# A change to a kernel

A Trainium2 kernel in raw Bass. Each change is traced through the code before it is run; then its result is given, and at the end why.

## The inputs

From the reference program:

~~~python
kernel_name = 'mk_gnn_resnorm_d2_gnn_r64_06a3cc'
~~~

The reference program's inputs, by name, type and shape:

~~~text
x: float32 [100000, 128]
src: int32 [25000]
dst: int32 [25000]
L0_gnn_W_msg: float32 [256, 128]
L0_gnn_b_msg: float32 [128]
L0_gnn_W_upd: float32 [256, 128]
L0_gnn_b_upd: float32 [128]
L1_gnn_W: float32 [128, 128]
L1_gnn_att_src: float32 [1, 4, 32]
L1_gnn_att_dst: float32 [1, 4, 32]
~~~

## The kernel

This version passes the check below. Parts that the changes do not touch are left out, as marked.

~~~python
from contextlib import ExitStack
import numpy as np
import concourse.bass as bass
from concourse import mybir
F32, BF16, F16, I32 = mybir.dt.float32, mybir.dt.bfloat16, mybir.dt.float16, mybir.dt.int32
ALU = mybir.AluOpType
ACT = mybir.ActivationFunctionType
AX = mybir.AxisListType
P = 128
EPS = 1e-5
ROOT_EPS = EPS ** 0.5
SLOPE = 0.2
BIG = 1e30
# ... lines 14 to 20 stand in the diff
SOFT_EXP = 18
SOFT_EXP2 = 20
# ... lines 23 to 25 left out
def build(nc, x, src, dst, w_msg, b_msg, w_upd, b_upd, w_att, att_src, att_dst, out, y_rows, src_rows, node_rows, h_rows, src_cols,
          late_rows, late_idx):
    N, D = x.shape
    E = src.shape[0]
    H, HD = att_src.shape[1], att_src.shape[2]
    T = -(-E // P)
    ST = 4
    NV = T // ST
    J = 4
    GROUP = P * J
# ... lines 36 to 51 stand in the diff
    x_main = x[0:FULL * GROUP, :].rearrange("(n p j) d -> n p (j d)", p=P, j=J)
    x_tail = x[FULL * GROUP:N, :].rearrange("(p j) d -> p (j d)", j=J)
    out_main = out[0:FULL * GROUP, :].rearrange("(n p j) d -> n p (j d)", p=P, j=J)
    out_tail = out[FULL * GROUP:N, :].rearrange("(p j) d -> p (j d)", j=J)
    with ExitStack() as ctx:
        def sb(name, shape, dt=F32):
            return ctx.enter_context(nc.sbuf_tensor(name, shape, dt))
        def sem(name):
            return ctx.enter_context(nc.semaphore(name))
        def sems(name, n):
            return [sem(f"{name}{k}") for k in range(n)]
        bank = ctx.enter_context(nc.psum_tensor("bank", [P, 8, 512], F32))
        rows = sb("rows", [P, T, D])
        src_i = sb("src_i", [P, T], I32)
        q_i = sb("q_i", [P, T], I32)
        place, counted, code, miss = sb("place", [P, 16]), sb("counted", [P, 16]), sb("code", [P, 8]), sb("miss", [P, 8])
        late_i, groups_due = sb("late_i", [P, LT], I32), sb("groups_due", [P, 1], I32)
        due = sb("due", [P, 1], I32)
        due_f = sb("due_f", [P, 1])
        next_first = sb("next_first", [P, 1], I32)
# ... lines 72 to 76 left out
        dst_inner = sb("dst_inner", [P, T], I32)
        first_end = sb("first_end", [P, T])
        first_at = sb("first_at", [P, 1], I32)
        first_write = sb("first_write", [P, 1], I32)
        first_base = sb("first_base", [P, 1], I32)
# ... lines 82 to 94 left out
        dst_i, dst_read, dst_write, iota_i = [hE[:, k, :].bitcast(I32) for k in range(4)]
# ... lines 96 to 115 left out
        x_in = sb("x_in", [P, 4, J * D])
        x_t = sb("x_t", [P, 2, J * D])
        out_st = sb("out_st", [P, 4, J * D])
# ... lines 119 to 125 stand in the diff
        ring = sb("ring", [P, 4, ST * D])
        e_t = sb("e_t", [P, 2, ST * D])
        delta = sb("delta", [P, 2, ST * D])
        y_src = delta
        y_e = sb("y_e", [P, 2, ST * D])
# ... lines 131 to 143 left out
        first_x1, first_h, first_sum, first_out = [y_e[:, 1, k * D:(k + 1) * D] for k in range(4)]
        first_self = x1_t[:, 0:D]
        scratch = out_st[:, :, :].rearrange("p k (j d) -> p (k j) d", d=D)
# ... lines 147 to 152 left out
        part = y_e[:, 0, :]
# ... lines 154 to 159 left out
        att_loaded = sem("att_loaded")
        pool_const = sem("pool_const")
        keys_made, look_pe, look_ready, src_cols_saved = sem("keys_made"), sem("look_pe"), sem("look_ready"), sem("src_cols_saved")
        src_b_landed, ge_made, look_made, found = sems("src_b_landed", 4), sem("ge_made"), sem("look_made"), sem("found")
# ... lines 164 to 166 left out
        x_loaded, out_stored = sems("x_loaded", 4), sems("out_stored", 4)
        xt_made, xt_ready, yz_made = sem("xt_made"), sem("xt_ready"), sem("yz_made")
        stats_done, q_made, s_made, out_ready = sem("stats_done"), sem("q_made"), sem("s_made"), sem("out_ready")
        root_done, ms_made, root_o_done = sem("root_done"), sem("ms_made"), sem("root_o_done")
        src_landed, src_saved, scanned = sems("src_landed", 4), sems("src_saved", 2), sem("scanned")
        a1_made, at_ready, a2_made, ysrc_made = sem("a1_made"), sem("at_ready"), sem("a2_made"), sem("ysrc_made")
        carry_made, carry_ready, carry_done = sem("carry_made"), sem("carry_ready"), sem("carry_done")
        dst_landed = sems("dst_landed", 4)
# ... lines 175 to 178 left out
        y_stored, node_stored = sems("y_stored", 2), sems("node_stored", 2)
        h_kept, h_stored = sem("h_kept"), sem("h_stored")
        late_idx_saved, late_idx_loaded = sem("late_idx_saved"), sem("late_idx_loaded")
        late_saved, late_loaded, late_scattered = sem("late_saved"), sem("late_loaded"), sem("late_scattered")
        due_made, h_loaded, first_h_landed, tail_carried = (sem("due_made"), sems("h_loaded", 4), sem("first_h_landed"),
                                                            sem("tail_carried"))
        ys_loaded, ds_landed = sems("ys_loaded", 4), sems("ds_landed", 4)
        sq2_done, c3_made, yt_ready, c4_made = sem("sq2_done"), sem("c3_made"), sem("yt_ready"), sem("c4_made")
        r2_made, h2_made = sem("r2_made"), sem("h2_made")
        alpha_made, soft_dve, soft_pe, soft_act = sem("alpha_made"), sem("soft_dve"), sem("soft_pe"), sem("soft_act")
        weighted, summed = sem("weighted"), sem("summed")
        sums_stored = sems("sums_stored", 2)
        first_x1_landed, first_sum_landed = sem("first_x1_landed"), sem("first_sum_landed")
        first_self_made, first_total, first_chain = sem("first_self_made"), sem("first_total"), sem("first_chain")
        first_root_done, first_fin, first_scattered = sem("first_root_done"), sem("first_fin"), sem("first_scattered")
        node_loaded = sems("node_loaded", 4)
        parts_made, total_made, moments, norm_ready, fin_made = (sem("parts_made"), sem("total_made"), sem("moments"),
# ... lines 196 to 198 left out
        out_scattered = sem("out_scattered")
        XT_BANK, YZ_BANK = 0, 2
# ... lines 201 to 210 stand in the diff
            n, u, k = g
            return (n - 1, u - 1, 3) if k == 0 else (n - 1, u, k - 1)
        def parts_of(g):
            return TAIL if isinstance(g[0], int) and g[0] == NG - 1 else P
        def prior(g):
            return None if g[0] == 0 else before(g)
        def fills(v):
            return v // 2 + 1
        def src_buf(u):
            k = u % 4
            return src_b2[:, k, :] if k < 2 else y_e[:, 1, (k - 2) * 2 * P:(k - 1) * 2 * P]
# ... lines 222 to 231 stand in the diff
            sp.dma_start(w_top, w_msg[0:D, :]).then_inc(w_loaded, 16)
            sp.dma_start(w_bot, w_msg[D:2 * D, :]).then_inc(w_loaded, 16)
# ... lines 234 to 238 left out
            with nc.allow_non_contiguous_dma(reason="attention vectors as columns, 512 B each"):
                sp.dma_start(att_col[:, 0:1], att_src.rearrange("o h (c u) -> (o h c) u", u=1)).then_inc(att_loaded, 16)
                sp.dma_start(att_col[:, 1:2], att_dst.rearrange("o h (c u) -> (o h c) u", u=1)).then_inc(att_loaded, 16)
# ... lines 242 to 248 left out
            with nc.allow_non_contiguous_dma(reason="the first destination of each partition"):
                sp.dma_start(next_first[0:P - 1, :], dst[T:P * T - T + 1 + 0:T].rearrange("(p t) -> p t", t=1)
                             ).then_inc(dst_loaded, 16)
            def load_x(g):
                n, u, k = g
                if not isinstance(n, int) or n >= 4:
                    sp.wait_ge(xt_made, n - 3)
                if isinstance(n, int) and n == NG - 1:
                    sp.dma_start(x_in[0:TAIL, k, :], x_tail).then_inc(x_loaded[k], 16)
                elif isinstance(n, int):
                    sp.dma_start(x_in[:, k, :], x_main[n]).then_inc(x_loaded[k], 16)
                else:
                    sp.dma_start(x_in[:, k, :], x_main[bass.ds(n, 1)].rearrange("a p f -> (a p) f")
                                 ).then_inc(x_loaded[k], 16)
            def store_out(g):
                n, u, k = g
                sp.wait_ge(out_ready, 2 * n + 2)
                if isinstance(n, int) and n == NG - 1:
                    sp.dma_start(out_tail, out_st[0:TAIL, k, :]).then_inc(out_stored[k], 16)
                elif isinstance(n, int):
                    sp.dma_start(out_main[n], out_st[:, k, :]).then_inc(out_stored[k], 16)
                else:
                    sp.dma_start(out_main[bass.ds(n, 1)].rearrange("a p f -> (a p) f"), out_st[:, k, :]
                                 ).then_inc(out_stored[k], 16)
            def ahead(g, by=3):
                n, u, k = g
                if isinstance(n, int) and n + by >= NG:
                    return None
                return (n + by, u + (k + by) // 4, (k + by) % 4)
            def dense(g):
                if ahead(g) is not None:
                    load_x(ahead(g))
                if prior(g) is not None:
                    store_out(prior(g))
            def load_src(u):
                atleast(sp, ge_made, u - 3)
                if u == 0:
                    sp.wait_ge(src_cols_saved, 32)
                sp.dma_start(src_buf(u), src_cols[2 * u:2 * u + 2, :].rearrange("(a t) p -> a (t p)", a=1
                                                                                ).to_broadcast([P, 2 * P])
                             ).then_inc(src_b_landed[u % 4], 16)
            def step_a(v, i, s, g, first):
                if v == 4:
# ... lines 292 to 298 stand in the diff
                sp.wait_ge(ysrc_made, v + 1)
                sp.dma_start(step_cols(src_rows, v), y_src[:, s % 2, :]).then_inc(src_saved[s % 2], 16)
            for k in range(3):
                load_x((k, 0, k))
            over_steps(0, step_a)
            sp.wait_ge(late_idx_saved, 16)
            sp.dma_start(late_i[0:LP, :], late_idx.rearrange("q t -> (q t)").rearrange("(p i) -> p i", i=LT)
                         ).then_inc(late_idx_loaded, 16)
            def store_node(v, i, s):
                sp.wait_ge(x1_made, v + 1)
                sp.dma_start(node_rows[:, bass.ds(v * ST * D, ST * D)], node[:, s % 2, :]).then_inc(node_stored[s % 2], 16)
            def store_y(v, s):
                sp.wait_ge(y_made, v + 1)
                sp.dma_start(y_rows[:, bass.ds(v * ST * D, ST * D)], y_e[:, s % 2, :]).then_inc(y_stored[s % 2], 16)
# ... lines 313 to 315 left out
            def step_b(v, i, s, g, first):
                dense(g)
                if v >= 2:
                    store_h(v - 2)
                if not first:
                    store_y(v - 1, (s + 1) % 2)
                    store_node(v - 1, None, (s + 1) % 2)
            over_steps(B0, step_b)
# ... lines 324 to 326 left out
            def load_ys(v):
                atleast(sp, c3_made, v - 3)
                atleast(sp, sq2_done, v - 3)
                sp.dma_start(ring[:, v % 4, :], src_rows[:, bass.ds(v * ST * D, ST * D)]).then_inc(ys_loaded[v % 4], 16)
# ... lines 331 to 336 left out
            sp.wait_ge(y_stored[0], 16 * (NV // 2 + 1))
# ... lines 338 to 351 stand in the diff
            sp.wait_ge(c3_made, NV)
# ... lines 353 to 358 left out
                sp.dma_start(h_buf(v), step_cols(h_rows, v)).then_inc(h_loaded[v % 4], 16)
            def store_sums(v):
                sp.wait_ge(summed, v * ST + ST)
                sp.dma_start(step_cols(src_rows, v), rows[:, v * ST:(v + 1) * ST, :].rearrange("p a d -> p (a d)")
                             ).then_inc(sums_stored[v % 2], 16)
            def store_late(v):
                sp.wait_ge(fin_made, v + 1)
                sp.dma_start(step_cols(late_rows, v), rows[EARLY:P, v * ST:(v + 1) * ST, :].rearrange("p a d -> p (a d)")
# ... lines 367 to 393 stand in the diff
            pool.memset(dst_i, SENT)
# ... lines 395 to 414 left out
            def gather(table, idx, t, dest, landed):
                pool.indirect_dma_start(dest, None, table, bass.IndirectOffsetOnAxis(ap=idx[:, t:t + 1], axis=0)
# ... lines 417 to 440 left out
            for v in range(NV):
# ... lines 442 to 444 left out
                for j in range(ST):
                    t = v * ST + j
                    pool.indirect_dma_start(tile_of(ring, k, j), None, y_rows.rearrange("p (t d) -> (p t) d", d=D),
                                            bass.IndirectOffsetOnAxis(ap=q_i[:, t:t + 1], axis=0),
                                            bounds_check=P * T - 1, oob_is_err=False).then_inc(ds_landed[k], 16)
# ... lines 450 to 452 left out
            pool.wait_ge(ge_made, NU)
            for dest, table, landed in ((first_x1, node_rows, first_x1_landed), (first_h, h_rows, first_h_landed)):
                pool.indirect_dma_start(dest, None, table.rearrange("p (t d) -> (p t) d", d=D),
                                        bass.IndirectOffsetOnAxis(ap=first_at[:, :], axis=0)).then_inc(landed, 16)
            pool.wait_ge(due_made, 1)
            stores_due = pool.value_load(groups_due[EARLY - 1:EARLY, 0:1], min_val=16, max_val=16 * (NG // 4))
            for k in range(4):
                pool.wait_ge(out_stored[k], stores_due)
            pool.tensor_tensor(due_f[:, :], ident[:, 0:1], ident[:, 0:1], ALU.subtract)
            for v in range(NV):
                if v == NV - 1:
                    pool.wait_ge(sums_stored[0], 16 * (NV // 2 + 1))
                    pool.wait_ge(sums_stored[1], 16 * (NV // 2))
                    pool.indirect_dma_start(first_sum, None, src_rows.rearrange("p (t d) -> (p t) d", d=D),
# ... lines 467 to 479 stand in the diff
                for i in range(4 * k, min(4 * k + 4, LT)):
                    pool.indirect_dma_start(out[:, :], bass.IndirectOffsetOnAxis(ap=late_i[0:LP, i:i + 1], axis=0),
                                            late_buf(k)[0:LP, (i % 4) * D:(i % 4 + 1) * D], None, bounds_check=N - 1,
                                            oob_is_err=False).then_inc(late_scattered, 16)
            pool.wait_ge(first_fin, 1)
            pool.indirect_dma_start(out[:, :], bass.IndirectOffsetOnAxis(ap=first_write[:, :], axis=0), first_out, None,
                                    bounds_check=N - 1, oob_is_err=False).then_inc(first_scattered, 16)
            pool.wait_ge(out_scattered, 16 * T)
            pool.wait_ge(late_scattered, 16 * LT)
            pool.wait_ge(first_scattered, 16)
        @block.tensor
        def _(pe):
# ... lines 492 to 511 left out
            def transpose_x(g):
                n, u, k = g
                parts = parts_of(g)
                pe.wait_ge(x_loaded[k], 16 * (u + 1))
                atleast(pe, xt_ready, n)
                for j in range(J):
                    mm = pe.transpose(bank[:, XT_BANK, j * P:j * P + parts], x_in[0:parts, k, j * D:(j + 1) * D],
                                      ident[0:parts, 0:parts])
                mm.then_inc(xt_made, 1)
            def make_yz(g):
                n, u, k = g
                parts = parts_of(g)
                pe.wait_ge(xt_ready, n + 1)
                for half in range(2):
                    atleast(pe, out_ready, 2 * n + half - 1)
                    b = YZ_BANK + half
                    pe.matmul(bank[0:parts, b, :], ones_b[:, 0:parts], bias_yz[:, :], start=True, stop=True)
                    for j in range(2):
                        r = (2 * half + j) * P
                        mm = pe.matmul(bank[0:parts, b, j * 256:j * 256 + 256], x_t[:, k % 2, r:r + parts], w_yz[:, :],
                                       start=False, stop=True, skip_group_check=True)
                    mm.then_inc(yz_made, 1)
# ... lines 534 to 562 left out
            def look_bank(u):
                return (6 if u < A_NU else 4) + u % 2
            def look_up(u):
# ... lines 566 to 569 left out
                if u == A_NU:
# ... lines 571 to 578 left out
            def step_a(v, i, s, g, first):
                transpose_x(g)
                if prior(g) is not None:
                    make_yz(prior(g))
                a2(v, s)
                look_setup(v)
                if 0 <= v - A_LOOK < A_NU:
# ... lines 586 to 589 left out
            over_steps(0, step_a)
# ... lines 591 to 596 left out
            def e2(v, s):
                pe.wait_ge(et_ready, v + 1)
                atleast(pe, y_made, v)
                if v == 0:
                    pe.wait_ge(found, A_NU)
# ... lines 602 to 619 left out
            def step_b(v, i, s, g, first):
                transpose_x(g)
                make_yz(prior(g))
                e2(v, s)
                if not first:
# ... lines 625 to 627 left out
                if not first:
# ... lines 629 to 633 left out
            pe.matmul(bank[:, 5, 0:D], carry_from[:, :], rows[:, T - 1, :], start=True, stop=True)
            pe.matmul(bank[:, 5, D:D + 1], carry_from[:, :], deg[:, T - 1:T], start=True, stop=True).then_inc(carry_made, 1)
            over_steps(B0, step_b)
# ... lines 637 to 645 left out
            def c4(v, k):
# ... lines 647 to 650 left out
                for j in range(ST):
# ... lines 652 to 658 stand in the diff
                if A_NU + 2 * v < NU:
                    look_up(A_NU + 2 * v)
# ... lines 661 to 671 stand in the diff
            soft_matmul(SOFT_MAX, ones_f[:, :], rest, bank[:, 1, :])
# ... lines 673 to 679 left out
            def total_terms(v, s):
                pe.wait_ge(parts_made, v + 1)
                pe.matmul(bank[:, 4 + s, :], ident[:, :], self_term[:, v % 2, :], start=False, stop=False)
# ... lines 683 to 698 stand in the diff
            pe.matmul(bank[:, 1, 0:D], ident[:, :], first_self, start=False, stop=False)
# ... lines 700 to 702 left out
        def _(act):
            def mean_square(out1, in_, squares_to):
                return nc.scalar.activation(squares_to, in_, ACT.Square, scale=float(D) ** -0.5, accum_out=out1)
            def dense_stats(g):
                n, u, k = g
                parts = parts_of(g)
                for half in range(2):
                    act.wait_ge(yz_made, 2 * n + half + 1)
                    for j in range(2):
                        last = mean_square(q_z[0:parts, half, j:j + 1], bank[0:parts, YZ_BANK + half, j * 256:j * 256 + 256],
                                           squares[0:parts, half, j, :])
                    last.then_inc(stats_done, 1)
                    act.wait_ge(stats_done, 2 * n + half + 1)
                    atleast(act, s_made, 2 * n + half - 1)
                    nc.scalar.activation(root_z[0:parts, half, :], q_z[0:parts, half, :], ACT.Sqrt,
                                         bias=eps_col[0:parts, 1:2]).then_inc(root_done, 1)
# ... lines 719 to 726 left out
            def step_a(v, i, s, g, first):
                if prior(g) is not None:
                    dense_stats(prior(g))
# ... lines 730 to 733 left out
            over_steps(0, step_a)
# ... lines 735 to 744 left out
            def edge_squares(v, rows_of, used, done):
# ... lines 746 to 749 left out
                act.wait_ge(ms_made, v + 1 if done is sq_done else v + 1 + NV)
                nc.scalar.activation(root_e[:, :], ms_e[:, :], ACT.Sqrt, bias=eps_col[:, 1:2]).then_inc(done, 1)
# ... lines 752 to 758 left out
            def step_b(v, i, s, g, first):
                if v >= 2:
                    keep_h(v - 2)
                dense_stats(prior(g))
                if not first:
                    keep_e3(v - 1)
                act.wait_ge(y_made, v + 1)
                edge_squares(v, y_e[:, s % 2, :], r_made, sq_done)
# ... lines 767 to 769 left out
            over_steps(B0, step_b)
# ... lines 771 to 773 left out
            def keep_c3(v, k):
# ... lines 775 to 792 stand in the diff
                act.wait_ge(xt_made, n + 1)
                act.wait_ge(yz_made, 2 * n - 2)
                src4 = bank[:, XT_BANK, :].rearrange("p (j r) -> p j r", j=J)[:, :, 0:parts]
                dst4 = x_t[:, k % 2, :].rearrange("p (j r) -> p j r", j=J)[:, :, 0:parts]
                nc.scalar.copy(dst4, src4).then_inc(xt_ready, 1)
            def root(v, s):
                act.wait_ge(mv_made, v + 1)
                atleast(act, rstd_made, v - 1)
                nc.scalar.activation(root_o[:, s % 2, :], mv[:, s % 2, :, 1], ACT.Sqrt, bias=eps_col[:, 0:1]
                                     ).then_inc(root_o_done, 1)
            def finish(v):
                act.wait_ge(norm_ready, v + 1)
                act.wait_ge(sums_stored[v % 2], 16 * (v // 2 + 1))
                if v < NV - 1:
                    act.wait_ge(summed, v * ST + ST + 1)
                else:
                    act.wait_ge(tail_carried, 1)
                for j in range(ST):
# ... lines 811 to 831 stand in the diff
            nc.scalar.activation(first_mv[:, 2:3], first_mv[:, 1:2], ACT.Sqrt, bias=eps_col[:, 0:1]).then_inc(first_root_done, 1)
            act.wait_ge(first_chain, 7)
            nc.scalar.activation(first_out, bank[:, 1, 0:D], ACT.Identity, bias=first_mv[:, 4:5], scale=first_mv[:, 3:4]
                                 ).then_inc(first_fin, 1)
        @block.vector
        def _(dve):
            v_ = nc.vector
            chain = {"setup": 0, "masks": 0, "soft": 0, "first": 0}
# ... lines 840 to 847 left out
            def make_masks():
# ... lines 849 to 851 left out
                v_.memset(eps_col[:, 0:1], EPS)
                v_.memset(eps_col[:, 1:2], EPS * EPS)
# ... lines 854 to 862 left out
                v_.tensor_scalar(dst_read, dst_i, float(N - 1), None, ALU.min)
# ... lines 864 to 867 left out
                mask_step(v_.scalar_tensor_tensor(dst_write, not_last[:, :], float(2 * N), dst_i, ALU.mult, ALU.add))
                v_.tensor_scalar(groups_due[:, :], due[:, :], 16.0, 16.0, ALU.mult, ALU.add).then_inc(due_made, 1)
                v_.tensor_tensor(key_h, key_h, is_last[:, :], ALU.mult)
                v_.scalar_tensor_tensor(dst_inner[:, :], in_first[:, :], float(2 * N), dst_write, ALU.mult, ALU.add)
# ... lines 872 to 875 left out
                mask_step(v_.tensor_scalar(first_n[:, 1:2], first_n[:, 1:2], float(-2 * N), float(2 * N), ALU.mult, ALU.add))
# ... lines 877 to 880 left out
                dve.wait_ge(masks_made, 1)
# ... lines 882 to 892 stand in the diff
                dve.wait_ge(setup_pe, 3)
# ... lines 894 to 923 left out
                for bias, blocks in ((bias_yz, (0, 1)), (bias_y, (0, 0)), (bias_c, (2, 2))):
                    for c, m in enumerate(blocks):
                        last = v_.tensor_copy(bias[:, :].rearrange("p (a c) -> p a c", a=2)[:, :, c * D:(c + 1) * D],
# ... lines 927 to 929 left out
            def keep_xt(g):
                n, u, k = g
                parts = parts_of(g)
                dve.wait_ge(xt_made, n + 1)
                atleast(dve, yz_made, 2 * n - 2)
                src4 = bank[:, XT_BANK, :].rearrange("p (j r) -> p j r", j=J)[:, :, 0:parts]
                dst4 = x_t[:, k % 2, :].rearrange("p (j r) -> p j r", j=J)[:, :, 0:parts]
                v_.tensor_copy(dst4, src4).then_inc(xt_ready, 1)
            def finish_dense(g):
                for half in range(2):
                    finish_half(g, half)
            def finish_half(g, half):
                n, u, k = g
                parts = parts_of(g)
                m = 2 * n + half + 1
                if half == 0:
                    atleast(dve, out_stored[k], 16 * u)
                dve.wait_ge(root_done, m)
                v_.reciprocal(s_z[0:parts, half, :], root_z[0:parts, half, :]).then_inc(s_made, 1)
                dve.wait_ge(s_made, m)
                z2 = bank[0:parts, YZ_BANK + half, :].rearrange("p (j c) -> p j c", j=2)[:, :, D:2 * D]
                s2 = s_z[0:parts, half, :].rearrange("p (j u) -> p j u", u=1).to_broadcast([parts, 2, D])
                o2 = out_st[0:parts, k, half * 2 * D:(half + 1) * 2 * D].rearrange("p (j d) -> p j d", j=2)
                v_.tensor_tensor(o2, z2, s2, ALU.mult).then_inc(out_ready, 1)
            def scan_tile(v, s, j):
                t = v * ST + j
                got = bank[:, 5, j * D:(j + 1) * D]
                if isinstance(t, int) and t == 0:
                    v_.tensor_copy(rows[:, 0, :], got).then_inc(scanned, 1)
                    return
                dve.wait_ge(scanned, t)
                v_.scalar_tensor_tensor(rows[:, bass.ds(t, 1), :].rearrange("p a d -> p (a d)"),
                                        rows[:, bass.ds(t - 1, 1), :].rearrange("p a d -> p (a d)"),
                                        same[:, bass.ds(t, 1)], got, ALU.mult, ALU.add).then_inc(scanned, 1)
# ... lines 964 to 986 left out
            def find(u):
                b = (6 if u < A_NU else 4) + u % 2
# ... lines 989 to 1008 left out
            def step_a(v, i, s, g, first):
                keep_xt(g)
                if prior(g) is not None:
                    finish_dense(prior(g))
# ... lines 1013 to 1017 left out
                if 0 <= u + 1 < A_NU:
                    reached(u + 1)
                if 0 <= u - 1 < A_NU:
# ... lines 1021 to 1024 left out
            over_steps(0, step_a)
# ... lines 1026 to 1031 left out
            def col(buf, t):
                return buf[:, bass.ds(t, 1)]
            def row(t):
                return rows[:, bass.ds(t, 1), :].rearrange("p a d -> p (a d)")
            def make_sums(v, i, s):
                k = 0
                atleast(dve, y_made, v)
                for j in range(ST):
                    t = v * ST + j
                    last = v_.scalar_tensor_tensor(delta[:, k, j * D:(j + 1) * D], carry_row[:, :], col(in_first, t), row(t),
                                                   ALU.mult, ALU.add)
                last.then_inc(sums_made, 1)
            def make_delta(v, s):
# ... lines 1045 to 1056 left out
                v_.tensor_tensor(y_e[:, k, :], delta[:, 0, :], bank[:, 6, :], ALU.add).then_inc(y_made, 1)
            def make_x1(v, k, stored):
# ... lines 1059 to 1063 left out
                for j in range(ST):
                    c = slice(j * D, (j + 1) * D)
                    last = v_.tensor_scalar(node[:, k, c], y_e[:, k, c], r_e[:, j:j + 1], None, ALU.mult)
# ... lines 1067 to 1070 left out
                                 bank[:, 4:6, 0:2 * HB].rearrange("p b (j c) -> p c b j", c=HB)[:, D:HB, :, :], 1.0, None, ALU.mult
                                 ).then_inc(a_kept, 1)
# ... lines 1073 to 1082 stand in the diff
                make_delta(v, s)
            dve.wait_ge(src_saved[0], 16 * (NV // 2 + 1))
            dve.wait_ge(src_saved[1], 16 * (NV // 2))
            over_steps(B0, step_b)
# ... lines 1087 to 1107 left out
            def spread_terms():
# ... lines 1109 to 1111 left out
                assert chain["soft"] == SOFT_BACK1
# ... lines 1113 to 1127 left out
            def keep_h2(v, k):
# ... lines 1129 to 1133 left out
                for b in range(2):
                    last = v_.tensor_tensor(edge_a[:, :, bass.ds(v * ST + 2 * b, 2)],
# ... lines 1136 to 1139 left out
            def alpha_add(v):
                now = bass.ds(v * ST, ST)
                dve.wait_ge(h2_made, v + 1)
                v_.tensor_tensor(hD[:, :, now], edge_a[:, :, now], hA[:, :, now], ALU.add).then_inc(alpha_made, 1)
            def alpha_leaky(v):
                now = bass.ds(v * ST, ST)
                dve.wait_ge(alpha_made, 3 * v + 1)
                v_.scalar_tensor_tensor(hD[:, :, now], hD[:, :, now], SLOPE, hD[:, :, now], ALU.mult, ALU.max
                                        ).then_inc(alpha_made, 1)
            def alpha_max(v):
# ... lines 1150 to 1156 stand in the diff
                    reached(u0 + 1)
                if v >= 2:
                    alpha_add(v - 2)
                keep_xt(g)
                if not first:
                    make_r2(v - 1)
                if v >= 2:
                    alpha_leaky(v - 2)
                if u0 < NU:
                    find(u0)
                    if u0 + 2 < NU:
                        reached(u0 + 2)
# ... lines 1169 to 1174 stand in the diff
                    keep_h2(v - 1, (s + 1) % 2)
                if u0 < NU:
                    find(u0 + 1)
                    if u0 + 3 < NU:
# ... lines 1179 to 1185 stand in the diff
                alpha_add(v)
                alpha_leaky(v)
# ... lines 1188 to 1194 left out
            soft(last, wait=False)
            assert chain["soft"] == SOFT_MAX
# ... lines 1197 to 1202 stand in the diff
            soft(v_.tensor_reduce(carry4[:, :], part.rearrange("p (h q) -> p h q", h=H), AX.X, ALU.max))
            for h in range(H):
# ... lines 1205 to 1208 left out
            assert chain["soft"] == SOFT_BACK2
# ... lines 1210 to 1214 left out
            assert chain["soft"] == SOFT_EXP
            soft(v_.tensor_tensor(heads(hC), heads(hC), heads(hA), ALU.subtract))
            soft(v_.tensor_scalar(heads(hC), heads(hC), 0.0, None, ALU.min), wait=False)
            assert chain["soft"] == SOFT_EXP2
# ... lines 1219 to 1222 left out
            assert chain["soft"] == SOFT_SUM
# ... lines 1224 to 1232 left out
            assert chain["soft"] == SOFT_BACK3
# ... lines 1234 to 1239 left out
            assert chain["soft"] == SOFT_W
            soft(v_.tensor_tensor(heads(hC), heads(hC), heads(hA), ALU.mult))
            soft(v_.tensor_scalar(heads(hC), heads(hC), 1.0, None, ALU.add))
            def first_step(ins, wait=True):
                chain["first"] += 1
                ins.then_inc(first_chain, 1)
                if wait:
                    dve.wait_ge(first_chain, chain["first"])
# ... lines 1248 to 1250 left out
            def weight(v):
                r = rows[:, bass.ds(v * ST, ST), :].rearrange("p j (h c) -> p j h c", c=HD)
                w = hE[:, :, bass.ds(v * ST, ST)].rearrange("p h (j u) -> p j h u", u=1).to_broadcast([P, ST, H, HD])
# ... lines 1254 to 1262 left out
            def self_part(v, s):
# ... lines 1264 to 1266 left out
                w = hC[:, :, bass.ds(v * ST, ST)].rearrange("p h (j u) -> p j h u", u=1).to_broadcast([P, ST, H, HD])
# ... lines 1268 to 1287 left out
            def scales(v, s):
# ... lines 1289 to 1291 left out
                v_.reciprocal(rstd[:, k, :], root_o[:, k, :]).then_inc(rstd_made, 1)
# ... lines 1293 to 1300 stand in the diff
                    if v > 0:
                        scales(v - 1, v - 1)
                    self_part(v, s)
                    edge_sum(v, 2)
                    edge_sum(v, 3)
                    weight(v + 1)
# ... lines 1307 to 1313 stand in the diff
                edge_sum(v, 1)
                self_part(v, s)
# ... lines 1316 to 1330 stand in the diff
            first_weights()
# ... lines 1332 to 1349 left out
def kernel(**inputs):
# ... lines 1351 to 1354 left out
    for name in _INS:
        a = np.ascontiguousarray(inputs[name])
        arrays[f"in_{name}"] = a
        args.append(nc.dram_tensor(f"in_{name}", a.shape, mybir.dt.from_np(a.dtype), kind="ExternalInput").ap())
    n, d = inputs["x"].shape
    tiles = -(-inputs["src"].shape[0] // P)
    out = nc.dram_tensor("out", (n, d), F32, kind="ExternalOutput").ap()
    y_rows = nc.dram_tensor("y_rows", (P, tiles * d), F32, kind="Internal").ap()
    src_rows = nc.dram_tensor("src_rows", (P, tiles * d), F32, kind="Internal").ap()
# ... lines 1364 to 1371 stand in the diff
~~~

## The check

Each version is built for the chip and then run in the instruction-level simulator with its race detector on. The run must end, and the outputs must be finite and agree with the reference within bounds. A version can fail by a data race, a semaphore race, a deadlock, NaN or inf, wrong values, a read of memory that it has not written, or a refusal by the build. The simulator fills memory that was never written with NaN and refuses most reads of bytes that still belong to an earlier tile.

## Change 1, to the kernel above

~~~diff
--- before.py
+++ after.py
@@ -14,7 +14,7 @@
 TINY = 1e-30
 ROUND = 1.5 * 2.0 ** 30
 NO_ROW = 1e6
-LATE = 20
+LATE, LATE_COLS = 14, 168
 SOFT_BACK1 = 2
 SOFT_MAX = 10
 SOFT_BACK2 = 15
@@ -36,16 +36,21 @@
     FULL = N // GROUP
     TAIL = (N - FULL * GROUP) // J
     NG = FULL + 1
-    B0, C0, D0 = NV, 2 * NV, 3 * NV
+    C_MORE = range(30, NV, 2)
+    B0, C0 = NV, 2 * NV
+    D0 = C0 + NV + len(C_MORE)
+    D_DENSE = NG - D0
+    ALL_LANES = 42
+    assert D_DENSE < ALL_LANES - 2
     assert D == P and T == NV * ST and N == FULL * GROUP + TAIL * J and NG == 4 * NV
     assert T * P - E < T and NV % 4 == 1
     NU = T // 2
     A_LOOK, A_NU = 8, 40
     EARLY = P - LATE
     LP = 112
-    LT = LATE * T // LP
+    LT = LATE * LATE_COLS // LP
     LS = -(-LT // 4)
-    assert LT * LP == LATE * T and LS <= 9
+    assert LT * LP == LATE * LATE_COLS and LATE_COLS == ALL_LANES * ST and LS <= 8
     EDGES_LAST = E - (P - 1) * T
     HA, HB = D + H, D + 2 * H
     SENT = N
@@ -119,7 +124,7 @@
         q_z = sb("q_z", [P, 2, 2])
         root_z = sb("root_z", [P, 2, 2])
         s_z = sb("s_z", [P, 2, 2])
-        eps_col = sb("eps_col", [P, 2])
+        eps_col = sb("eps_col", [P, 4])
         junk = sb("junk", [P, D])
         squares = sb("squares", [P, 2, 2, 2 * D], BF16)
         squares_e = sb("squares_e", [P, ST, D], BF16)
@@ -201,10 +206,24 @@
         def atleast(eng, s, value):
             if not isinstance(value, int) or value > 0:
                 eng.wait_ge(s, value)
+        def group(g):
+            return g, g // 4, g % 4
         def over_steps(g0, step):
             for v in range(NV):
-                g = g0 + v
-                step(v, v // 4, v % 4, (g, g // 4, g % 4), v == 0)
+                step(v, v // 4, v % 4, group(g0 + v), v == 0)
+        def c_groups(v):
+            g = C0 + v + sum(w < v for w in C_MORE)
+            return [group(g + k) for k in range(2 if v in C_MORE else 1)]
+        def over_c_steps(step):
+            for v in range(NV):
+                step(v, v // 4, v % 4, c_groups(v), v == 0)
+        def d_group(v):
+            return group(D0 + v) if v < D_DENSE else None
+        def d_prior(v):
+            return group(D0 + v - 1) if 0 < v <= D_DENSE else None
+        def over_d_steps(step):
+            for v in range(NV):
+                step(v, v // 4, v % 4, d_group(v), d_prior(v))
         def is_end(v):
             return isinstance(v, int) and v == NV - 1
         def before(g):
@@ -222,10 +241,10 @@
         def h_buf(v):
             return (node if v % 4 < 2 else e_t)[:, v % 2, :]
         def late_buf(k):
-            return x_in[:, k, :] if k < 4 else out_st[:, k - 4, :] if k < 8 else y_e[:, 0, :]
+            return x_in[:, k, :] if k < 4 else out_st[:, k - 4, :]
         def step_cols(table, v):
             return table[:, bass.ds(v * ST * D, ST * D)]
-        LAST_GROUP = (NG - 1, NG // 4 - 1, 3)
+        LAST_C = group(D0 - 1)
         block = ctx.enter_context(nc.Block())
         @block.sync
         def _(sp):
@@ -292,7 +311,7 @@
                     sp.wait_ge(look_ready, 1)
                     sp.dma_start(src_cols[0:P, :], src_t[:, 0:P]).then_inc(src_cols_saved, 16)
                     sp.dma_start(src_cols[P:T, :], src_t[0:T - P, P:2 * P]).then_inc(src_cols_saved, 16)
-                    sp.dma_start(late_idx[:, :], dst_inner[EARLY:P, :]).then_inc(late_idx_saved, 16)
+                    sp.dma_start(late_idx[:, :], dst_inner[EARLY:P, 0:LATE_COLS]).then_inc(late_idx_saved, 16)
                 dense(g)
                 if 0 <= v - A_LOOK + 3 < A_NU:
                     load_src(v - A_LOOK + 3)
@@ -338,14 +357,15 @@
             sp.wait_ge(y_stored[1], 16 * (NV // 2))
             for u in range(A_NU, A_NU + 4):
                 load_src(u)
-            def step_c(v, i, s, g, first):
+            def step_c(v, i, s, gs, first):
+                for u in (A_NU + 2 * v + 2, A_NU + 2 * v + 3):
+                    if v > 0 and u < NU:
+                        load_src(u)
                 if v > 0 and v + 3 < NV:
                     load_ys(v + 3)
-                dense(g)
-                for u in (A_NU + 2 * v + 4, A_NU + 2 * v + 5):
-                    if u < NU:
-                        load_src(u)
-            over_steps(C0, step_c)
+                for g in gs:
+                    dense(g)
+            over_c_steps(step_c)
             sp.wait_ge(node_stored[0], 16 * (NV // 2 + 1))
             sp.wait_ge(node_stored[1], 16 * (NV // 2))
             sp.wait_ge(h_stored, 16 * NV)
@@ -367,27 +387,30 @@
                              ).then_inc(late_saved, 16)
             for v in range(3):
                 load_d(v)
-            def step_d(v, i, s, g, first):
+            store_out(LAST_C)
+            def step_d(v, i, s, g, done):
                 if v > 0:
                     store_sums(v - 1)
-                dense(g)
+                if g is not None and ahead(g) is not None:
+                    load_x(ahead(g))
                 if v + 3 < NV:
                     load_d(v + 3)
-                if v >= 3:
+                if v >= 3 and v - 3 < ALL_LANES:
                     store_late(v - 3)
-            over_steps(D0, step_d)
+                if done is not None:
+                    store_out(done)
+                if v == ALL_LANES + 3:
+                    load_late()
+            late_tiles = late_rows.rearrange("q (t d) -> (q t) d", d=D).rearrange("(p i) d -> p (i d)", i=LT)
+            def load_late():
+                sp.wait_ge(late_saved, 16 * ALL_LANES)
+                for k in range(4):
+                    sp.wait_ge(out_stored[k], 16 * (NG // 4))
+                for k in range(LS):
+                    w = min(4, LT - 4 * k) * D
+                    sp.dma_start(late_buf(k)[0:LP, 0:w], late_tiles[:, 4 * k * D:4 * k * D + w]).then_inc(late_loaded, 16)
+            over_d_steps(step_d)
             store_sums(NV - 1)
-            store_out(LAST_GROUP)
-            for v in range(NV - 3, NV):
-                store_late(v)
-            sp.wait_ge(late_saved, 16 * NV)
-            sp.wait_ge(xt_made, NG)
-            for k in range(4):
-                sp.wait_ge(out_stored[k], 16 * (NG // 4))
-            late_tiles = late_rows.rearrange("q (t d) -> (q t) d", d=D).rearrange("(p i) d -> p (i d)", i=LT)
-            for k in range(LS):
-                w = min(4, LT - 4 * k) * D
-                sp.dma_start(late_buf(k)[0:LP, 0:w], late_tiles[:, 4 * k * D:4 * k * D + w]).then_inc(late_loaded, 16)
         @block.gpsimd
         def _(pool):
             pool.memset(src_i[:, :], 0)
@@ -467,13 +490,15 @@
                                             bass.IndirectOffsetOnAxis(ap=first_at[:, :], axis=0)
                                             ).then_inc(first_sum_landed, 16)
                 pool.wait_ge(fin_made, v + 1)
+                if v == ALL_LANES:
+                    for k in range(4):
+                        pool.wait_ge(out_stored[k], 16 * (NG // 4))
+                lanes = EARLY if v < ALL_LANES else P
                 for j in range(ST):
                     t = v * ST + j
-                    pool.indirect_dma_start(out[:, :], bass.IndirectOffsetOnAxis(ap=dst_inner[0:EARLY, t:t + 1], axis=0),
-                                            rows[0:EARLY, t, :], None, bounds_check=N - 1, oob_is_err=False
+                    pool.indirect_dma_start(out[:, :], bass.IndirectOffsetOnAxis(ap=dst_inner[0:lanes, t:t + 1], axis=0),
+                                            rows[0:lanes, t, :], None, bounds_check=N - 1, oob_is_err=False
                                             ).then_inc(out_scattered, 16)
-            for k in range(4):
-                pool.wait_ge(out_stored[k], 16 * (NG // 4))
             pool.wait_ge(late_idx_loaded, 16)
             for k in range(LS):
                 pool.wait_ge(late_loaded, 16 * LS)
@@ -652,7 +677,8 @@
                     mm = pe.matmul(bank[:, 6 + j // 2, (j % 2) * HA:(j % 2 + 1) * HA], e_t[:, k, j * P:(j + 1) * P],
                                    w_ha[:, 0:HA], start=True, stop=True)
                 mm.then_inc(c4_made, 1)
-            def step_c(v, i, s, g, first):
+            def step_c(v, i, s, gs, first):
+                g = gs[0]
                 transpose_x(g)
                 if not first:
                     c3(v - 1, (s + 1) % 2)
@@ -661,11 +687,15 @@
                 make_yz(prior(g))
                 if A_NU + 2 * v + 1 < NU:
                     look_up(A_NU + 2 * v + 1)
+                for g in gs[1:]:
+                    transpose_x(g)
+                    make_yz(prior(g))
                 if first:
                     soft_matmul(SOFT_BACK1, back_from[:, :], hA[:, :, 0], bank[:, 6, 0:H])
                 else:
                     c4(v - 1, (s + 1) % 2)
-            over_steps(C0, step_c)
+            over_c_steps(step_c)
+            make_yz(LAST_C)
             c3(NV - 1, (NV - 1) % 2)
             c4(NV - 1, (NV - 1) % 2)
             pe.wait_ge(h2_made, NV)
@@ -683,16 +713,17 @@
                 pe.wait_ge(summed, v * ST + ST)
                 pe.matmul(bank[:, 4 + s, :], ident[:, :], rows[:, v * ST:(v + 1) * ST, :].rearrange("p a d -> p (a d)"),
                           start=False, stop=True).then_inc(total_made, 1)
-            def step_d(v, i, s, g, first):
-                transpose_x(g)
-                make_yz(prior(g))
-                if first:
+            def step_d(v, i, s, g, done):
+                if g is not None:
+                    transpose_x(g)
+                if done is not None:
+                    make_yz(done)
+                if v == 0:
                     pe.wait_ge(soft_dve, SOFT_W)
                 total_x1(v, s)
                 total_terms(v, s)
-            over_steps(D0, step_d)
+            over_d_steps(step_d)
             pe.matmul(bank[:, 1, 0:D], carry_from[:, :], rows[:, T - 1, :], start=True, stop=False).then_inc(tail_carried, 1)
-            make_yz(LAST_GROUP)
             pe.wait_ge(first_x1_landed, 16)
             pe.matmul(bank[:, 1, 0:D], ident[:, :], first_x1, start=False, stop=False)
             pe.wait_ge(first_self_made, 1)
@@ -775,18 +806,22 @@
                 act.wait_ge(c3_made, v + 1)
                 atleast(act, c4_made, v - 1)
                 nc.scalar.copy(e_t[:, k, :], bank[:, 1, :]).then_inc(yt_ready, 1)
-            def step_c(v, i, s, g, first):
+            def step_c(v, i, s, gs, first):
                 if not first:
                     keep_c3(v - 1, (s + 1) % 2)
-                dense_stats(prior(g))
+                for g in gs:
+                    dense_stats(prior(g))
                 act.wait_ge(ds_landed[s], 16 * ST * (i + 1))
                 edge_squares(v, ring[:, s, :], r2_made, sq2_done)
-            over_steps(C0, step_c)
+            over_c_steps(step_c)
+            dense_stats(LAST_C)
             keep_c3(NV - 1, (NV - 1) % 2)
+            nc.scalar.activation(eps_col[:, 2:3], eps_col[:, 0:1], ACT.Exp)
             act.wait_ge(soft_dve, SOFT_EXP)
             nc.scalar.activation(hB[:, :, :], hB[:, :, :], ACT.Exp).then_inc(soft_act, 1)
             act.wait_ge(soft_dve, SOFT_EXP2)
             nc.scalar.activation(hC[:, :, :], hC[:, :, :], ACT.Exp).then_inc(soft_act, 1)
+            nc.scalar.activation(eps_col[:, 3:4], eps_col[:, 0:1], ACT.Sqrt, bias=eps_col[:, 1:2])
             def keep_xt_d(g):
                 n, u, k = g
                 parts = parts_of(g)
@@ -811,21 +846,22 @@
                     last = nc.scalar.activation(rows[:, v * ST + j, :], bank[:, 4 + v % 4, j * D:(j + 1) * D], ACT.Identity,
                                                 bias=shift[:, v % 2, j:j + 1], scale=rstd[:, v % 2, j:j + 1])
                 last.then_inc(fin_made, 1)
-            def step_d(v, i, s, g, first):
-                keep_xt_d(g)
+            def step_d(v, i, s, g, done):
+                if g is not None:
+                    keep_xt_d(g)
+                if v > 3:
+                    finish(v - 2)
+                if done is not None:
+                    dense_stats(done)
                 if v in (1, 2):
                     finish(v - 1)
-                elif v > 3:
-                    finish(v - 2)
-                dense_stats(prior(g))
                 if v < 2:
                     root(v, v)
                 elif v > 2:
                     root(v - 1, v - 1)
             act.wait_ge(c4_made, NV)
-            over_steps(D0, step_d)
+            over_d_steps(step_d)
             finish(NV - 2)
-            dense_stats(LAST_GROUP)
             root(NV - 1, NV - 1)
             finish(NV - 1)
             act.wait_ge(first_chain, 5)
@@ -882,11 +918,11 @@
             def make_weights():
                 dve.wait_ge(pool_const, 8)
                 dve.wait_ge(w_loaded, 7 * 16)
-                dve.wait_ge(att_loaded, 32)
                 mask_step(v_.tensor_tensor(u_x, u_x, ident[:, :], ALU.add))
                 mask_step(centre(w_cx, u_x, 0))
                 mask_step(centre(u_a, u_a, 1))
                 mask_step(centre(b_rows, b_rows, 2))
+                dve.wait_ge(att_loaded, 32)
                 v_.tensor_scalar(att_blk[:, 0:H], head_mask, att_col[:, 0:1], None, ALU.mult)
                 v_.tensor_scalar(att_blk[:, H:2 * H], head_mask, att_col[:, 1:2], None, ALU.mult).then_inc(setup_dve, 1)
                 make_masks()
@@ -1073,10 +1109,10 @@
             def stored_before(v, i, s):
                 return v // 2
             def step_b(v, i, s, g, first):
+                keep_xt(g)
+                make_sums(v, i, s)
                 if not first:
                     make_x1(v - 1, (s + 1) % 2, 16 * stored_before(v - 1, i, s - 1))
-                keep_xt(g)
-                make_sums(v, i, s)
                 if v >= 2:
                     keep_a(v - 2)
                 finish_dense(prior(g))
@@ -1150,7 +1186,8 @@
                 now = bass.ds(v * ST, ST)
                 dve.wait_ge(alpha_made, 3 * v + 2)
                 v_.tensor_tensor(hE[:, :, now], hE[:, :, now], hD[:, :, now], ALU.max).then_inc(alpha_made, 1)
-            def step_c(v, i, s, g, first):
+            def step_c(v, i, s, gs, first):
+                g = gs[0]
                 u0 = A_NU + 2 * v
                 if first:
                     reached(u0)
@@ -1169,6 +1206,9 @@
                 if v >= 2:
                     alpha_max(v - 2)
                 finish_dense(prior(g))
+                for g in gs[1:]:
+                    keep_xt(g)
+                    finish_dense(prior(g))
                 if first:
                     spread_terms()
                 else:
@@ -1179,7 +1219,7 @@
                         reached(u0 + 3)
                     if v % 2 == 1 or u0 + 2 == NU:
                         name_rows((u0 + 1) // 4)
-            over_steps(C0, step_c)
+            over_c_steps(step_c)
             make_r2(NV - 1)
             keep_h2(NV - 1, (NV - 1) % 2)
             for v in (NV - 2, NV - 1):
@@ -1197,6 +1237,7 @@
             v_.tensor_scalar(junk[:, :], back_from[:, :], BIG, -BIG, ALU.mult, ALU.add).then_inc(masks_chain, 1)
             chain["masks"] += 1
             dve.wait_ge(masks_chain, chain["masks"])
+            finish_dense(LAST_C)
             dve.wait_ge(soft_pe, 2)
             soft(v_.tensor_tensor(part.rearrange("p (h q) -> p h q", h=H), bank[:, 1, :].rearrange("p (h q) -> p h q", h=H),
                                   junk[:, :].rearrange("p (u q) -> p u q", u=1).to_broadcast([P, H, P]), ALU.add))
@@ -1293,8 +1334,7 @@
                 dve.wait_ge(rstd_made, v + 1)
                 v_.scalar_tensor_tensor(shift[:, k, :], mv[:, k, :, 0], -0.5, rstd[:, k, :], ALU.mult, ALU.mult
                                         ).then_inc(norm_ready, 1)
-            def step_d(v, i, s, g, first):
-                done = prior(g)
+            def step_d(v, i, s, g, done):
                 edge_sum(v, 0)
                 if v < 3:
                     edge_sum(v, 1)
@@ -1307,7 +1347,8 @@
                     if v < 2:
                         norms(v, v)
                         moments_of(v, v)
-                    finish_dense(done)
+                    if done is not None:
+                        finish_dense(done)
                     return
                 if v > 3:
                     scales(v - 2, s + 2)
@@ -1316,15 +1357,16 @@
                 edge_sum(v, 2)
                 norms(v - 1, s + 3)
                 edge_sum(v, 3)
-                finish_half(done, 0)
+                if done is not None:
+                    finish_half(done, 0)
                 moments_of(v - 1, s + 3)
-                finish_half(done, 1)
+                if done is not None:
+                    finish_half(done, 1)
                 if not is_end(v):
                     weight(v + 1)
             weight(0)
-            over_steps(D0, step_d)
+            over_d_steps(step_d)
             scales(NV - 2, NV - 2)
-            finish_dense(LAST_GROUP)
             norms(NV - 1, NV - 1)
             moments_of(NV - 1, NV - 1)
             scales(NV - 1, NV - 1)
@@ -1364,8 +1406,8 @@
     node_rows = nc.dram_tensor("node_rows", (P, tiles * d), F32, kind="Internal").ap()
     h_rows = nc.dram_tensor("h_rows", (P, tiles * d), F32, kind="Internal").ap()
     src_cols = nc.dram_tensor("src_cols", (tiles, P), F32, kind="Internal").ap()
-    late_rows = nc.dram_tensor("late_rows", (LATE, tiles * d), F32, kind="Internal").ap()
-    late_idx = nc.dram_tensor("late_idx", (LATE, tiles), I32, kind="Internal").ap()
+    late_rows = nc.dram_tensor("late_rows", (LATE, LATE_COLS * d), F32, kind="Internal").ap()
+    late_idx = nc.dram_tensor("late_idx", (LATE, LATE_COLS), I32, kind="Internal").ap()
     build(nc, *args, out, y_rows, src_rows, node_rows, h_rows, src_cols, late_rows, late_idx)
     result = run_bass_kernel_spmd(nc, [arrays], core_ids=[0])
     return result.results[0]["out"]
~~~

### Trace

1. Diff, in order.
- Constants: `LATE` 20 to 14, `LATE_COLS` 168; `C_MORE`, `D0`, `D_DENSE`, `ALL_LANES`, `LT`, `LS`.
- `eps_col` gets 4 columns.
- New helpers `group`, `c_groups`, `d_group`, `d_prior` and loop drivers.
- `late_buf` loses its `y_e` branch; `LAST_GROUP` becomes `LAST_C`.
- SP: shorter `late_idx` store; C loads reordered; D stores and late loads moved into the loop.
- Pool: all lanes from step 42, with the `out_stored` waits moved there.
- PE, ACT, DVE: a second dense group in some C steps, `LAST_C` closed after C, D dense work optional (banks 0, 2, 3).
- ACT: two small activations. DVE: `att_loaded` wait moved; `make_x1` after `make_sums`.
- DRAM `late_rows`, `late_idx` shrink.

2. Sizes. The old assertions need 20·T divisible by 112, `LT` at most 36, T = 4·NV and NV % 4 = 1. NV = 49 fits (T = 196, old `LT` = 35, old `LS` = 9), with NG = 196 and NU = 98; NV = 21 also fits the divisibility, but then `A_NU` = 40 and `A_LOOK` = 8 give an A phase too short for 40 lookups. With 49, `C_MORE` is 30, 32, ..., 48, ten items; D0 = 98 + 49 + 10 = 157; D_DENSE = 39, below 40. `LT` = 14·168/112 = 21, `LS` = 6. All asserts hold.

3. Group coverage. `c_groups(0)` is 98; v=30 gives 128 and 129; v=31 gives 130; v=32 gives 131, 132; v=48 gives 155, 156. `LAST_C` is 156. D v=0 is 157, v=38 is 195. `d_prior` is None at 0, 157 at v=1, 195 at v=39, None later. Every group is transposed, made, finished and stored once.

4. Does a doubled C step deadlock? Take v=30. PE: transpose 128, c3(29), `make_yz(127)`, transpose 129, `make_yz(128)`, c4(29). Transpose 129 waits `xt_ready` 129, given by DVE `keep_xt(128)`. `make_yz(128)` waits `out_ready` 255 and 256, both from `finish_dense(127)`. DVE does that finish before `keep_xt(129)`, whose wait `yz_made` 256 is `make_yz(127)` complete. ACT `dense_stats(128)` waits `s_made` 255 and 256, again from group 127. DVE then finishes 128 and reaches `keep_h2(29)`, which needs c4, issued after `make_yz(128)`. No edge goes backward. Lookups have u = 40 + 2·30 = 100, beyond NU, so none mix in.

5. SP in doubled steps: `dense(128)` loads 131 after `xt_made` 128, i.e. transpose 127, the former user of slot 3. `dense(129)` loads 132 after `xt_made` 129 and stores 128 after `out_ready` 258. Slots agree.

6. The moved `load_src`. Formerly u = 44, 45 loaded at the end of step 0; now at the start of step 1. DVE needs them at `reached(u0 + 2)` and `reached(u0 + 3)` in step 1. Can SP get there? SP step 0 waits for `store_out(97)`, produced by DVE in step 0; `load_src(45)` waits `ge_made` 42, also step 0. In general step v waits `ge_made` up to 40 + 2v, while DVE step v-1 ends at 42 + 2v. The last pair is 96, 97 at v=27. Closed by those counts.

7. `LAST_C` at the seam. PE `make_yz(156)` waits `xt_ready` 157 (DVE step 48) and `out_ready` 311, 312 (`finish_dense(155)`, step 48). ACT stats follow, and DVE `finish_dense(LAST_C)` waits `out_stored[0]` 624, group 152, stored by SP in C. SP `store_out(LAST_C)` waits `out_ready` 314, after its C loop. The soft matmul printed there writes bank 1, while this uses banks 2 and 3. PE `make_yz(157)` waits `out_ready` 313, 314, so it does not overwrite what DVE reads.

8. `x_t` changes writer from DVE to ACT at 157: `act.wait_ge(yz_made, 2 * n - 2)` is 312, group 155, the last reader of that parity. Bank 0 is protected because transpose 157 waits `xt_ready` 157.

9. ACT order in D. Step 1: keep 158, stats 157, `finish(0)`, `root(1)`. Stats 157 waits `make_yz(157)`, which PE issues before `total_x1`. `finish(0)` waits `norm_ready` 1 from DVE `scales(0)` in step 1, fed by `root(0)` in step 0, and `sums_stored[0]` 16 from SP step 1's first action. Step 20: `finish(18)` needs `scales(18)`, issued in DVE step 20 ahead of the `finish_half` calls; then stats 176 feed those. No cycle. From v=40 `done` is None on all five sides.

10. SP in D at v=20: `store_late(17)` waits `fin_made` 18, ACT step 19; `store_out(176)` waits DVE step 20. Neither needs a later SP action. `load_x` ends with 195 at v=35.

11. Removed `sp.wait_ge(xt_made, NG)`: may `load_late` overwrite `x_in` under a transpose? It runs at v=45, after `store_out` of 195 at v=39 waited `out_ready` 392. That follows stats, `make_yz(195)`, its `xt_ready`, and transpose 195. `out_st` slots 0 and 1 are covered by `out_stored[k]` 784 for all k. Store 41 was issued at v=44, and `late_saved` 672 covers all 42. The Trainium skill's DMA page says only the full completion count proves landing; these are full totals.

12. Late layout: 14·168 = 2352 = 112·21 for both rows and indices, flattened in the same order. k=5 moves one tile width. `late_loaded` reaches 96 and `late_scattered` 336, matching Pool's waits.

13. Pool at v=42 waits `fin_made` 43, then `out_stored` 784, met by SP step 39. Steps 0 to 41 cover lanes 0 to 113, the late path covers lanes 114 to 127 of columns 0 to 167, and steps 42 to 48 cover all lanes of 168 to 195. No tile is missed or doubled. `stores_due` reads partition 113, the new last early lane; its producer `groups_due` is written for every partition. Pool's wait cannot block D, since `fin_made` and the dense chain take nothing from Pool's scatters.

14. `eps_col[:, 2:3]` and `[:, 3:4]` are written by ACT and read by no printed line; inputs are columns 0 and 1, set by DVE and already used by ACT. Exp(1e-5) and the square root are finite. Eight more bytes are outweighed by `late_i` losing 56.

15. `att_loaded` now precedes the first printed read of `att_col`. Centring takes `u_x`, `u_a` and `b_rows`, under `w_loaded`.

16. Phase B: `make_sums(v)` writes `delta[:, 0]` after `y_made` v, while `make_x1(v-1)` reads `y_e` of the other slot. Can `keep_xt` now wait on work that needs `make_x1(v-1)`? Transpose g heads PE step v; two of PE's later parts are guarded by `if not first`, and ACT's `keep_e3(v - 1)` sits in step v, which places x1(v-1) consumers in step v. `store_node(v-1)` in SP step v comes after `dense`. The bodies of `make_x1` and PE's tail are left out, so the printed lines show no cycle or shared buffer.

17. Forecast: no fault found. The riskiest access is the earlier late load into `x_in` and `out_st`, closed by `sp.wait_ge(out_stored[k], 16 * (NG // 4))` and the chain through `out_ready`. What risk remains is in the left-out phase B lines and any hidden use of those two buffers.

Verdict before the run: it passes the check (chance of passing: 85 in 100).

### Result

The version failed with a semaphore race.

~~~text
SemaphoreRace: SP (I-1915) increments semaphore 210:sums_stored0 from 320 to 336 and is not ordered after Activation (I-16018)'s wait for it >= 320, which can be met by SP (I-1897) (incremented it to 320) and also by this update: on hardware the wait may pass after either.
~~~

## Trying a fix

SP's `store_sums(40)` raises `sums_stored[0]` from 320 to 336. Activation waits for at least 320 in `finish(38)`: 16 * (38 // 2 + 1) = 320, supplied by `store_sums(38)`. SP issues store 40 at step 41, after `summed` 164, which does not follow `finish(38)`. Formerly, SP's step 40 waited in `store_out` for `out_ready`, whose `dense_stats` followed `finish(38)` in ACT step 40. With `D_DENSE` = 39, `done` is None from step 40, and `store_late(37)` proves only `fin_made` 38. Stores 40 to 44 lack that link, and later ones have no adequate wait either. A repair must order `store_sums(v)` after `finish(v - 2)`, hence `fin_made` at least v - 1. Putting it in `store_sums` covers both semaphores and the final call after the loop.

~~~diff
--- before.py
+++ after.py
@@ -379,4 +379,5 @@
                 sp.dma_start(h_buf(v), step_cols(h_rows, v)).then_inc(h_loaded[v % 4], 16)
             def store_sums(v):
+                atleast(sp, fin_made, v - 1)
                 sp.wait_ge(summed, v * ST + ST)
                 sp.dma_start(step_cols(src_rows, v), rows[:, v * ST:(v + 1) * ST, :].rearrange("p a d -> p (a d)")
~~~

Count v - 1 of `fin_made` comes after the `sums_stored` wait in `finish(v - 2)`, so store 40 follows the wait for 320. `finish(v - 2)` needs store v - 2, `scales(v - 2)` and one sum of step v - 1, none of which needs store v; no cycle appears among printed lines. No storage is added. The remaining risk is another order formerly carried by the dense groups, likely in left-out guards of `load_d` or the PE terms. Chance of passing: 82 in 100.

The patched version passed the check.

The run confirms that the added wait closes the reported race and adds no deadlock; the patched version was not run on a chip. It cures the fault. Through v = 39 the wait repeats an order that `store_out` already gave. From v = 40 it gives up overlap between `store_sums(v)` and the end of `finish(v - 2)`, and holds back SP's later work. "A repair must order `store_sums(v)` after `finish(v - 2)`" is too strict: it is enough that the increment follows the wait in `finish(v - 2)`, or that SP itself waits for the full count of store v - 2 on `sums_stored[v % 2]` before it issues store v.

## Why change 1 failed

An increment that a wait did not count is safe when it is ordered after that wait, or after the increments that the wait counted. The skipped dense group removed the first order. Nothing but that wait gave the second: both stores are issued by SP, and before store 40 only the waiting `finish` learns that store 38 has landed.

The Trainium skill's DMA page says two in-flight DMAs sharing a semaphore can let a wait pass before the first has landed. A chip could therefore overwrite `rows` while store 38 still reads it; this was not run.

The trace in hindsight. Step 9 went wrong. It reached the exact place, "From v=40 `done` is None on all five sides", and asked only whether anything could block. It checked `sums_stored[0]` at 16 in the first trips and never asked what keeps `store_sums(v + 2)` behind `finish(v)`'s wait once `store_out(done)` stops. Comparing SP steps 40 and 41 with ACT step 40 would have shown it: the last `out_ready` wait is in step 39, and `store_late(38)` comes after `store_sums(40)`. The patched version puts the missing wait ahead of that store.

"Five sides" is also a miscount: `over_d_steps` runs on SP, PE, ACT and DVE, four.

Step 11 holds: it used the `out_ready` wait of the last `store_out` as an ordering edge for the late loads. Neither it nor step 9 asked which other orderings end with that wait. Step 17 put the remaining risk in left-out lines and hidden uses of two buffers, while the deciding waits are printed.

To carry over. When a change ends one stream of work early inside a shared loop, list the orderings its waits gave to the other streams. For each semaphore that a later trip raises again, check that the next increment still follows the previous wait, or the increments which that wait counted, from the first trip without that work.
